# A change to a kernel

A Trainium2 kernel in raw Bass. Each change is traced through the code before it is run; then its result is given, and at the end why.

## The inputs

From the reference program:

~~~python
kernel_name = 'mk_adaln_d1_jaxref_r8_e7a46e'
~~~

The reference program's inputs, by name, type and shape:

~~~text
L0_attn_x: float32 [4, 512, 256]
L0_attn_wq: float32 [2048, 256]
L0_attn_wk: float32 [2048, 256]
L0_attn_wv: float32 [2048, 256]
L0_attn_wo: float32 [256, 2048]
L0_attn_q_norm_w: float32 [128]
L0_attn_k_norm_w: float32 [128]
L0_attn_rope_cos: float32 [256, 64]
L0_attn_rope_sin: float32 [256, 64]
L0_ffn_gate_weight: float32 [64, 256]
L0_ffn_Wg: float32 [64, 176, 256]
L0_ffn_Wu: float32 [64, 176, 256]
L0_ffn_Wd: float32 [64, 256, 176]
L0_ffn_Sg: float32 [352, 256]
L0_ffn_Su: float32 [352, 256]
L0_ffn_Sd: float32 [256, 352]
L0_c: float32 [4, 256]
L0_wmod: float32 [256, 1536]
~~~

## The kernel

This version passes the check below. Parts that the changes do not touch are left out, as marked.

~~~python
from contextlib import ExitStack
import concourse.bass as bass
from concourse import mybir
F32 = mybir.dt.float32
I32 = mybir.dt.int32
U32 = mybir.dt.uint32
F32R = mybir.dt.float32r
ALU = mybir.AluOpType
ACT = mybir.ActivationFunctionType
X = mybir.AxisListType.X
P = 128
B, T, D = 4, 512, 256
TT = T // P
NT = B * TT
NTOK = B * T
KC = D // P
H, DH = 16, 128
CAP = 50.0
E, M = 64, 176
MC = 88
MS = 352
K, NG, GS, TG = 6, 8, 8, 3
C = 96
# ... lines 24 to 41 stand in the diff
SPREAD = {9: (0, 3), 10: (3, 4), 11: (7, 4), 12: (11, 1), 13: (12, 4), 14: (16, 4), 15: (20, 4)}
def build(nc, x, wqkv, wo, qkw, cossin, ct, wmod, gate, sgu, sd, wgu, wd, out):
    with ExitStack() as ctx:
        def sb(name, shape, dt=F32):
            return ctx.enter_context(nc.sbuf_tensor(name, shape, dt))
        def sem(name):
            return ctx.enter_context(nc.semaphore(name))
        ps = ctx.enter_context(nc.psum_tensor("ps", [P, 8, 512], F32))
        h2_d = nc.dram_tensor("h2_rows", (NTOK, D), F32, kind="Internal").ap()
        buf_d = nc.dram_tensor("slot_rows", (E * C, RW), F32, kind="Internal").ap()
# ... lines 52 to 58 stand in the diff
        modt = sb("modt", [P, 4, B])
        w95 = sb("w95", [P, NT, E])
        ident = sb("ident", [P, P])
        neghalf = sb("neghalf", [P, 8])
        gates = sb("gates", [P, KC, E])
        wge = sb("wge", [P, GEARLY, KC, 2 * M])
        wde = sb("wde", [MR, EARLY, 2, D])
        warena = sb("warena", [P, KC * H * 3 * DH])
        wq = warena[:].rearrange("p (k h c) -> p k h c", k=KC, h=H)
        wos = sb("wos", [P, H, D])
        arena2 = sb("arena2", [P, 8704])
        at = [0]
        def part(n):
# ... lines 72 to 86 stand in the diff
        lrow = sb("lrow", [E, RW])
        lidx = sb("lidx", [E, 1], I32)
        sq = part(TT * 2 * DH).rearrange("p (i c d) -> p i c d", i=TT, c=2)
        qn = part(TT * DH).rearrange("p (i d) -> p i d", i=TT)
        kr = part(TT * DH).rearrange("p (i d) -> p i d", i=TT)
        on = part(TT * DH).rearrange("p (i d) -> p i d", i=TT)
        ot = part(T)
        yacc = part(TT * D).rearrange("p (i d) -> p i d", i=TT)
# ... lines 95 to 97 left out
        rat = [at[0] - KC * 6 * D - 6 * D]
        def again(shape, dt=F32):
# ... lines 100 to 112 left out
        h2s = again([KC, T])
# ... lines 114 to 139 left out
        sc = sb("sc", [P, KC, B])
# ... lines 141 to 149 stand in the diff
        acts = warena[:, 2560:2560 + NACT * T].rearrange("p (m t) -> p m t", m=NACT)
        sg = warena[:, 5120:5120 + 2 * T].rearrange("p (a t) -> p a t", a=2)
        h2t = warena[:, half:half + B * KC * T].rearrange("p (b k t) -> p b k t", b=B, k=KC)
        sds = wos[:, 8:11, :]
        w95t = warena[0:E, 2 * NT * D:2 * NT * D + NTOK]
        o95 = vx[0:E, 0:D]
        lastf = vx[0:E, D:D + 1]
        o95g = pay[:].rearrange("p i d -> p (i d)")[0:E, 0:B * D].rearrange("p (b d) -> p b d", b=B)
# ... lines 158 to 186 stand in the diff
        trir = sb("trir", [P, P], F32R)
# ... lines 188 to 192 left out
        iotae = sb("iotae", [P, E])
# ... lines 194 to 209 stand in the diff
        ys = [sem(f"ys{a}") for a in range(NACC)]
        o95s = [sem(f"o95s{i}") for i in range(ORING)]
        acc_in = [sem(f"acc_in{b}") for b in range(B)]
        block = ctx.enter_context(nc.Block())
        sflat = ps[:, 4:7, :].rearrange("p a c -> p (a c)")
        yps = ps[:, 4:6, :].rearrange("p a (u d) -> p (a u) d", d=D)
        def cnt(b, n):
            return b * H + (n + 1)
        def head(n):
            return n % H if isinstance(n, int) else n
        def some(count):
            return not (isinstance(count, int) and count <= 0)
# ... lines 222 to 235 left out
        def _(sp):
# ... lines 237 to 243 left out
            sp.dma_start(css[:], cossin).then_inc(s["ld_small"], 16)
            sp.dma_start(wq[:, :, nf:H, :], wqkv[:, :, nf:H, :]).then_inc(s["ld_wqkv"], 16)
# ... lines 246 to 262 stand in the diff
            def rows_of(b):
                sp.dma_start(rcur[:].rearrange("p c d -> p (c d)"),
                             mod_d[b, 0:3, :].rearrange("c d -> (c d)").unsqueeze(0).to_broadcast([P, 3 * D])).then_inc(s["rows_in"], 16)
# ... lines 266 to 271 stand in the diff
                sp.dma_start(h2_rows[:, bass.ds(b, 1)].squeeze(1), pay[:, :, 0:D]).then_inc(s["h2_out"], 16)
# ... lines 273 to 280 left out
            sp.wait_ge(s["wl_rdy"], cnt(B - 1, 7))
# ... lines 282 to 333 stand in the diff
            for b in range(B):
                sp.wait_ge(s["cmb"], b + 1)
                sp.dma_start(out[b * T:(b + 1) * T].rearrange("(i p) d -> p i d", p=P), xs[:, b * TT:(b + 1) * TT, :]).then_inc(s["outd"], 16)
            sp.wait_ge(s["outd"], 16 * B)
# ... lines 338 to 345 stand in the diff
            pool.wait_ge(s["consts"], 3)
            pool.affine_select(out=ident[:], in_=ident[:], compare_op=ALU.not_equal, fill=1.0, base=0,
                               pattern=[[-1, P]], channel_multiplier=1).then_inc(s["consts"], 1)
# ... lines 349 to 355 stand in the diff
            pool.memset(lrow[:, D + 1:D + K], 0.0).then_inc(s["lrow_rdy"], 1)
            pool.iota(lrow[:, D + K:TOK], pattern=[[0, K]], base=0, channel_multiplier=1, allow_small_or_imprecise_dtypes=True).then_inc(s["lrow_rdy"], 1)
# ... lines 358 to 360 left out
            pool.iota(iota96[:], pattern=[[C, E]], base=0, channel_multiplier=0, allow_small_or_imprecise_dtypes=True).then_inc(s["consts"], 1)
            pool.iota(iotat[:], pattern=[[P, NT]], base=0, channel_multiplier=1, allow_small_or_imprecise_dtypes=True).then_inc(s["consts"], 1)
# ... lines 363 to 381 stand in the diff
                d = prob[:, OFF[3]:OFF[3] + P]
                pool.affine_select(out=d, in_=d, compare_op=ALU.is_ge, fill=0.0, base=0,
# ... lines 384 to 389 left out
            def period(b, p):
# ... lines 391 to 396 left out
                first, many = SPREAD[p] if static and p in SPREAD and has_before(b) else (0, 0)
# ... lines 398 to 401 left out
                    norms(b, p + 2)
# ... lines 403 to 416 stand in the diff
                for p in range(SIDE, H):
# ... lines 418 to 429 left out
            pool.indirect_dma_start(lrow[:, 0:D], None, h2_d, bass.IndirectOffsetOnAxis(ap=lidx[:, 0:1], axis=0),
                                    bounds_check=NTOK - 1, oob_is_err=False).then_inc(s["last_gat"], 16)
            for i in range(TT // 2, TT):
# ... lines 433 to 444 stand in the diff
            act_ = nc.scalar.activation
            a.wait_ge(s["ld_c"], 16)
# ... lines 447 to 471 left out
            def cap(b, n):
                for q, (j, w) in ((1, (0, 512)), (2, (1, 384)), (2, (3, 128)), (3, (2, 256))):
                    a.wait_ge(s["s_rdy"], 3 * cnt(b, n) + (q - 3))
                    act_(prob[:, OFF[j]:OFF[j] + w], sflat[:, OFF[j]:OFF[j] + w], ACT.Tanh,
                         scale=rn[:, bass.ds(head(n), 1), TT + j:TT + j + 1].squeeze(1)).then_inc(s["capped"], 1)
            def exps(b, n):
                a.wait_ge(s["capped"], 4 * cnt(b, n))
# ... lines 479 to 485 stand in the diff
                a.wait_ge(s["qt_ps"], cnt(b, n))
                act_(qth[:], ps[:, 2, :], ACT.Copy).then_inc(s["qth_rdy"], 1)
# ... lines 488 to 497 left out
            def period(b, p):
                static = isinstance(p, int)
                cap(b, p)
                if some(cnt(b, p - 1)):
# ... lines 502 to 507 stand in the diff
                if isinstance(p, int) and p == 4 and has_before(b):
# ... lines 509 to 538 left out
            def shared_silu(j):
                mw = MSC[j % 3][1]
                a.wait_ge(s["sg_ps"], j + 1)
# ... lines 542 to 547 stand in the diff
            shared_silu(2)
# ... lines 549 to 560 left out
            def e_orow(e, base):
                a.wait_ge(s["dn_ps"], base + e + 1)
# ... lines 563 to 602 stand in the diff
                v.wait_ge(s["aggr"], TT * (l + 1))
# ... lines 604 to 612 left out
            def h_low(b):
                for k in range(KC):
                    v.wait_ge(s["h_high"], KC * b + k + 1)
                    tt(htl[:, k, :], full[:, k, :], hth[:, k, :].bitcast(F32), ALU.subtract).then_inc(s["ht_rdy"], 1)
            def weights_low(b, n):
# ... lines 618 to 634 stand in the diff
            def h2_modulated(b):
                v.wait_ge(s["xn_rdy"], TT * (ln2(b) + 1))
# ... lines 637 to 643 stand in the diff
                ins.then_inc(s["hmod"], 2)
# ... lines 645 to 657 left out
            def qk_t(b, n):
                v.wait_ge(s["qth_rdy"], cnt(b, n))
                tt(qtl[:], ps[:, 2, :], qth[:].bitcast(F32), ALU.subtract).then_inc(s["qt_rdy"], 1)
# ... lines 661 to 673 stand in the diff
                nc.vector.reciprocal(rden[:, 0:3], o3[:, :, DH]).then_inc(s["den_rdy"], 1)
                nc.vector.reciprocal(rden[:, 3:4], ps[:, 6, 256 + DH:257 + DH]).then_inc(s["den_rdy"], 1)
# ... lines 676 to 689 left out
                    v.wait_ge(s["rt"], STEPS * b + rt[0])
# ... lines 691 to 702 stand in the diff
                rt[0] = 0
# ... lines 704 to 714 left out
            def route_experts(b):
                max8(b, w8, tmp, K)
# ... lines 717 to 723 stand in the diff
                step(b, tt(pay[:, :, D:D + K], w8[:, :, 0:K], e3(rs, K), ALU.mult), False)
                step(b, cp(pay[:, :, TOK].bitcast(I32), iotat[:, bass.ds(b * TT, TT)]), False)
# ... lines 726 to 758 left out
            def rows_clamped():
                v.wait_ge(s["clamp"], 3)
                ts(mrow[:, 0:4:3, :], mrow[:, 0:4:3, :], 0.25, None, ALU.max).then_inc(s["clamp"], 1)
                v.wait_ge(s["clamp"], 4)
# ... lines 763 to 770 stand in the diff
                    if p == 1:
# ... lines 772 to 844 left out
            for b in range(B - 1):
                for p in range(SIDE, H):
                    period(b, p)
                for p in range(SIDE):
                    period(b + 1, p)
# ... lines 850 to 870 stand in the diff
                    v.wait_ge(s["x_shared"], b)
                tt(shr[:, 2 * q:2 * q + 2, :], ps[:, 4 + q, :].rearrange("p (i d) -> p i d", i=2),
                   rgb[:, b:b + 1, :].to_broadcast([P, 2, D]), ALU.mult).then_inc(s["shr_rdy"], 1)
            def shared_res(b):
                v.wait_ge(s["shr_rdy"], 2 * b + 2)
                xb = xs[:, b * TT:(b + 1) * TT, :]
                tt(xb, xb, shr, ALU.add).then_inc(s["x_shared"], 1)
            def shared_add(b):
# ... lines 879 to 884 stand in the diff
            ln_stats(ln2(B - 1), B - 1)
# ... lines 886 to 917 left out
            shared_mul(10)
# ... lines 919 to 928 stand in the diff
                tt(act[:, e % 2], ps[0:C, 1 + e % 2, M:2 * M], gact[:, e % 2], ALU.mult).then_inc(s["act_rdy"], 1)
            def e_act_t(e, base):
                v.wait_ge(s["tr2_ps"], base + e + 1)
                cp(actt[:, e % 2], ps[0:MC, 3, 0:2 * C].rearrange("p (m c) -> p m c", m=2)).then_inc(s["actt_rdy"], 1)
            def e_period(e, base):
# ... lines 934 to 959 stand in the diff
            sums_added(0)
            last_added(2)
# ... lines 962 to 966 left out
        def _(pe):
# ... lines 968 to 1004 left out
            def qk_t(b, n):
                pe.wait_ge(s["q_scaled"], cnt(b, n))
                pe.wait_ge(s["v_copied"], cnt(b, n))
                for i in range(TT):
                    last = pe.transpose(ps[:, 2, i * P:(i + 1) * P], qn[:, i, :], ident[:])
                last.then_inc(s["qt_ps"], 1)
                for i in range(TT):
                    last = pe.transpose(ps[:, 3, i * P:(i + 1) * P], kr[:, i, :], ident[:])
                last.then_inc(s["kt_ps"], 1)
# ... lines 1014 to 1022 stand in the diff
                        pe.wait_ge(s["rows_sb"], 1)
                    for m, (kp, qp) in enumerate(((kth, qth), (kth, qtl), (ktl, qth))):
                        last = mm(sflat[:, OFF[j]:OFF[j] + w], kp[:, j * P:(j + 1) * P], qp[:, T - w:T], start=(m == 0), stop=(m == 2))
                    if j != 1:
                        last.then_inc(s["s_rdy"], 1)
            def o_t(b, n):
                pe.wait_ge(s["o_normed"], 2 * cnt(b, n))
                for i in range(TT):
                    last = pe.transpose(ps[:, 7, i * P:(i + 1) * P], on[:, i, :], ident[:])
# ... lines 1032 to 1040 stand in the diff
                    pe.wait_ge(s["ot_rdy"], cnt(b, n - 1))
# ... lines 1042 to 1124 left out
            for b in range(B - 1):
                for p in range(SIDE, H):
                    period(b, p)
                for p in range(SIDE):
                    period(b + 1, p)
# ... lines 1130 to 1136 stand in the diff
                if b > 0:
                    pe.wait_ge(s["shr_rdy"], 2 * b)
                for q in qs:
                    for i in range(2 * q, 2 * q + 2):
                        for m, (m0, mw) in enumerate(MSC):
                            last = mm(ps[:, 4 + q, (i % 2) * D:(i % 2 + 1) * D], acts[0:mw, (3 * b + m) % NACT, i * P:(i + 1) * P], sds[0:mw, m, :],
                                      start=(m == 0), stop=(m == 2))
# ... lines 1144 to 1150 stand in the diff
            router(B - 1)
# ... lines 1152 to 1167 left out
            shared_up(11)
# ... lines 1169 to 1175 stand in the diff
                last.then_inc(s["tr1_ps"], 1)
# ... lines 1177 to 1219 left out
def kernel(**inputs):
# ... lines 1221 to 1247 left out
    for name, v in arrays.items():
        feed[f"in_{name}"] = c(v)
        args.append(nc.dram_tensor(f"in_{name}", v.shape, F32, kind="ExternalInput").ap())
    args.append(nc.dram_tensor("out_0", (NTOK, D), F32, kind="ExternalOutput").ap())
# ... lines 1252 to 1254 left out
~~~

## The check

Each version is built for the chip and then run in the instruction-level simulator with its race detector on. The run must end, and the outputs must be finite and agree with the reference within bounds. A version can fail by a data race, a semaphore race, a deadlock, NaN or inf, wrong values, a read of memory that it has not written, or a refusal by the build. The simulator fills memory that was never written with NaN and refuses most reads of bytes that still belong to an earlier tile.

## Change 1, to the kernel above

~~~diff
--- before.py
+++ after.py
@@ -24,18 +24,21 @@
 MSC = [(0, 128), (128, 128), (256, 96)]
 OFF = [0, 512, 1024, 896]
 PW = 1536
-GEARLY = 7
+GEARLY = 5
 EARLY = 4
-RING = 13
-ORING = 4
+RING = 18
+CUTS = ((38, 4), (50, 3), (64, 2))
+ORING = 5
 XR = 8
+TR = 16
+LEAD = 6
 MR = 96
 AHEAD = 7
 SIDE = 12
 STEPS = 61
 TOK = D + 2 * K
 RW = TOK + 1
-NACC = 2
+NACC = 4
 NACT = 5
 SKIP = 8192.0
 NOTOK = 4096
@@ -52,7 +55,6 @@
         h2t_d = nc.dram_tensor("h2_transposed", (B, P, KC * T), F32, kind="Internal").ap()
         acc_d = [nc.dram_tensor(f"acc{a}", (NTOK, D), F32, kind="Internal").ap() for a in range(NACC)]
         mod_d = nc.dram_tensor("mod_rows", (B, 4, D), F32, kind="Internal").ap()
-        o95_d = nc.dram_tensor("last_rows", (E, D), F32, kind="Internal").ap()
         xs = sb("xs", [P, NT, D])
         rcur = sb("rcur", [P, 3, D])
         rgb = sb("rgb", [P, B, D])
@@ -72,15 +74,9 @@
             v = arena2[:, at[0]:at[0] + n]
             at[0] += n
             return v
-        hth = sb("hth", [P, KC, T], F32R)
-        htl = sb("htl", [P, KC, T], F32R)
-        wh = sb("wh", [P, KC, 3 * DH], F32R)
-        wl = sb("wl", [P, KC, 3 * DH], F32R)
         xn = sb("xn", [P, TT, D])
-        qth = sb("qth", [P, T], F32R)
-        qtl = sb("qtl", [P, T], F32R)
-        kth = sb("kth", [P, T], F32R)
-        ktl = sb("ktl", [P, T], F32R)
+        woh = sb("woh", [P, D], F32R)
+        wol = sb("wol", [P, D], F32R)
         prob = sb("prob", [P, PW])
         vx = sb("vx", [P, 4 * TT * (DH + 1)])
         pay = sb("pay", [P, TT, RW])
@@ -141,9 +137,7 @@
         bst = sb("bst", [P, TT, 6])
         mv = sb("mv", [P, TT, 2])
         rstd = sb("rstd", [P, TT])
-        holdp = sb("holdp", [P, 5])
         warm = sb("warm", [P, 1])
-        holdv = sb("holdv", [P, 8])
         half = H * 3 * DH
         sgus = warena[:, 0:KC * 2 * MS].rearrange("p (k u m) -> p k u m", k=KC, u=2)
         shr = warena[:, 1536:1536 + TT * D].rearrange("p (i d) -> p i d", i=TT)
@@ -158,29 +152,18 @@
         xg = arena2[:, 0:XR * RW].rearrange("p (u d) -> p u d", u=XR)
         xgt = h2s.rearrange("p k t -> p (k t)")[:, 0:2 * KC * C].rearrange("p (u k c) -> p u k c", u=2, k=KC)
         gact = h2s.rearrange("p k t -> p (k t)")[0:C, 2 * KC * C:2 * KC * C + 2 * M].rearrange("p (u m) -> p u m", u=2)
-        wcol = h2s.rearrange("p k t -> p (k t)")[0:C, 2 * KC * C + 2 * M:2 * KC * C + 2 * M + XR * (2 + K)].rearrange("p (u c) -> p u c", u=XR)
+        wcol = h2s.rearrange("p k t -> p (k t)")[0:C, 2 * KC * C + 2 * M:2 * KC * C + 2 * M + TR * (2 + K)].rearrange("p (u c) -> p u c", u=TR)
+        tokc = h2s.rearrange("p k t -> p (k t)")[0:C, 2 * KC * C + 2 * M + TR * (2 + K):2 * KC * C + 2 * M + TR * (3 + K)].bitcast(I32)
         xnf = xn[:].rearrange("p i d -> p (i d)")
         act = xnf[0:C, 0:2 * M].rearrange("p (u m) -> p u m", u=2)
         actt = xnf[0:MC, 512:512 + 4 * C].rearrange("p (u m c) -> p u m c", u=2, m=2)
-        orow = wos[0:C, 0:ORING, :]
+        orow = [wos[0:C, c, :] for c in (0, 1, 2, 3, 15)]
         late = XR * RW
-        def gu_place(v):
-            return v.rearrange("p (k m) -> p k m", k=KC)
-        def wd_place(v):
-            return v.rearrange("p (m d) -> p m d", m=2)
-        GW, DW, tail = 2 * KC * M, 2 * D, half + 4096
-        wgus = [wge[:, u] for u in range(GEARLY)]
-        wgus += [gu_place(prob[:, u * GW:(u + 1) * GW]) for u in range(2)]
-        wgus += [gu_place(arena2[:, late + u * GW:late + (u + 1) * GW]) for u in range(2)]
-        wgus += [gu_place(warena[:, tail + u * GW:tail + (u + 1) * GW]) for u in range(2)]
-        wds = [wde[:, u] for u in range(EARLY)]
-        wds += [wd_place(vx[0:MR, (u + 1) * DW:(u + 2) * DW]) for u in range(3)]
-        wds += [wos[0:MR, c:c + 2, :] for c in (4, 6, 11, 13)]
-        wds += [wd_place(arena2[0:MR, late + 2 * GW:late + 2 * GW + DW]), wd_place(warena[0:MR, tail + 2 * GW:tail + 2 * GW + DW])]
-        assert late + 2 * GW + DW <= 4096 and len(wgus) == RING and len(wds) == RING
-        accs = [warena[:, a * NT * D:(a + 1) * NT * D].rearrange("p (i d) -> p i d", i=NT) for a in range(NACC)]
+        accs = [warena[:, NT * D:2 * NT * D].rearrange("p (i d) -> p i d", i=NT), wos[:],
+                warena[:, 0:NT * D].rearrange("p (i d) -> p i d", i=NT)]
+        accs.append(accs[0])
         def acc_of(e):
-            return e % NACC
+            return e % next(n for cut, n in CUTS if e < cut)
         def adds(a, e):
             return 16 * sum(acc_of(n) == a for n in range(e))
         tri = sb("tri", [P, P])
@@ -194,16 +177,50 @@
         iota96 = sb("iota96", [P, E])
         iotat = sb("iotat", [P, NT], I32)
         iotat1 = sb("iotat1", [P, NT])
-        zrow = sb("zrow", [P, D])
-        names = """ld_x0 ld_wq0 ld_x ld_c ld_wmod ld_wmod2 ld_small ld_wqkv ld_wo ld_gate ld_sh consts fills zeros tables
+        heads = ctx.enter_context(ExitStack())
+        def hb(name, shape):
+            return heads.enter_context(nc.sbuf_tensor(name, shape, F32R))
+        hth = hb("hth", [P, KC, T])
+        htl = hb("htl", [P, KC, T])
+        wh = hb("wh", [P, KC, 3 * DH])
+        wl = hb("wl", [P, KC, 3 * DH])
+        qth = hb("qth", [P, T])
+        qtl = hb("qtl", [P, T])
+        kth = hb("kth", [P, T])
+        ktl = hb("ktl", [P, T])
+        oth = hb("oth", [P, T])
+        otl = hb("otl", [P, T])
+        heads.close()
+        late_gu = [sb("late_h", [P, KC * T]), sb("late_l", [P, KC * T]), sb("late_wh", [P, KC * 3 * DH]), sb("late_wl", [P, KC * 3 * DH])]
+        late_wd = [sb(f"late_t{i}", [P, T]) for i in range(6)]
+        def gu_place(v):
+            return v.rearrange("p (k m) -> p k m", k=KC)
+        def wd_place(v):
+            return v.rearrange("p (m d) -> p m d", m=2)
+        GW, DW, tail = 2 * KC * M, 2 * D, half + 4096
+        wgus = [wge[:, u] for u in range(GEARLY)]
+        wgus += [gu_place(arena2[:, rat[0] + u * GW:rat[0] + (u + 1) * GW]) for u in range(2)]
+        wgus += [gu_place(m[:, 0:GW]) for m in late_gu]
+        wgus += [gu_place(warena[:, tail + u * GW:tail + (u + 1) * GW]) for u in range(2)]
+        wgus += [gu_place(prob[:, u * GW:(u + 1) * GW]) for u in range(2)]
+        wgus += [gu_place(arena2[:, late + u * GW:late + (u + 1) * GW]) for u in range(2)]
+        wgus += [gu_place(rcur[:].rearrange("p c d -> p (c d)")[:, 0:GW])]
+        wds = [wde[:, u] for u in range(EARLY)]
+        wds += [wos[0:MR, c:c + 2, :] for c in (4, 6, 11, 13)]
+        wds += [wd_place(m[0:MR, :]) for m in late_wd[0:4]]
+        wds += [wd_place(vx[0:MR, (u + 1) * DW:(u + 2) * DW]) for u in range(3)]
+        wds += [wd_place(m[0:MR, :]) for m in late_wd[4:6]]
+        wds += [wd_place(arena2[0:MR, late + 2 * GW:late + 2 * GW + DW])]
+        assert late + 2 * GW + DW <= 4096 and rat[0] + 2 * GW <= 8704 and len(wgus) == RING and len(wds) == RING
+        names = """ld_x0 ld_wq0 ld_x ld_c ld_wmod ld_wmod2 ld_small ld_wqkv ld_wo ld_gate ld_sh consts fills tables
             silu_c modt_ps rows_ps modt_sb rows_sb clamp mrow_rdy mrow_out rows_in g_rdy
             wh_rdy wl_rdy h_full h_high stats aggr var_eps rstd_rdy xn_rdy hmod xt_ps ht_rdy h2t_out h2_out logit_ps
             qkv_rdy squared k_copied v_copied ss_rdy r_tmp r_rdy q_scaled qt_ps kt_ps qth_rdy kth_rdy qt_rdy kt_rdy
-            s_rdy sum_inv probs pos_w capped expd p_rdy o_rdy den_rdy o_normed ot_ps ot_rdy y_rdy y_added h2s_rdy x2_rdy
+            s_rdy sum_inv probs pos_w capped expd p_rdy o_rdy den_rdy o_normed ot_ps oth_rdy ot_rdy woh_rdy wol_rdy y_rdy y_added h2s_rdy x2_rdy
             ones_rdy lrow_rdy rt soft rt_exp sel_rdy pos_rdy lastp_rdy lastt_ps slot_rdy tabw tab_free last_in lastp_upd carry pos_used last_gat
             last_out w95_ps w95_sb ld_sh3 ld_sd sg_ps sg_act sa_rdy sdn_ps shr_rdy
             tr1_ps xgt_rdy gu_ps gact_rdy act_rdy tr2_ps actt_rdy dn_ps orow_rdy
-            wcol_rdy x_shared o95_ld o95_g cmb_ps cmb cmb2 outd""".split()
+            wcol_rdy x_shared o95_g cmb_ps cmb cmb2 outd""".split()
         s = {n: sem(n) for n in names}
         xg_in = [sem(f"xg_in{i}") for i in range(XR)]
         w_in = [sem(f"w_in{i}") for i in range(RING)]
@@ -246,17 +263,20 @@
             sp.dma_start(xs[:, TT:NT, :], xr[:, TT:NT, :]).then_inc(s["ld_x"], 16)
             sp.dma_start(wos[:], wo).then_inc(s["ld_wo"], 16)
             sp.dma_start(gates[:], gate).then_inc(s["ld_gate"], 16)
-            for u in range(GEARLY):
-                sp.dma_start(wgus[u], wgu[u]).then_inc(w_in[u], 16)
-            for u in range(EARLY):
-                sp.dma_start(wds[u], wd[u]).then_inc(w_in[u], 16)
+            def gate_ups(us):
+                for u in us:
+                    sp.dma_start(wgus[u], wgu[u]).then_inc(w_in[u], 16)
+            def downs(us):
+                for u in us:
+                    sp.dma_start(wds[u], wd[u]).then_inc(w_in[u], 16)
+            gate_ups(range(GEARLY))
+            downs(range(EARLY))
             sp.wait_ge(s["fills"], 2)
             sp.dma_start(buf_d.rearrange("(a p) c -> p a c", p=P),
                          pay[:, 0, :].unsqueeze(1).to_broadcast([P, E * C // P, RW])).then_inc(s["tables"], 16)
-            sp.wait_ge(s["zeros"], 1)
             for a in range(NACC):
                 sp.dma_start(acc_d[a].rearrange("(i p) d -> p i d", p=P),
-                             zrow[:].unsqueeze(1).to_broadcast([P, NT, D])).then_inc(s["tables"], 16)
+                             pay[:, 0, 0:D].unsqueeze(1).to_broadcast([P, NT, D])).then_inc(s["tables"], 16)
             sp.wait_ge(s["mrow_rdy"], 1)
             sp.dma_start(mod_d, mrow).then_inc(s["mrow_out"], 16)
             sp.wait_ge(s["mrow_out"], 16)
@@ -266,6 +286,7 @@
             rows_of(0)
             sp.dma_start(rgb[:], mod_d[:, 3, :].unsqueeze(0).to_broadcast([P, B, D])).then_inc(s["rows_in"], 16)
             h2_rows = h2_d.rearrange("(b i p) d -> p b i d", b=B, p=P)
+            gate_ups(range(5, 7))
             sp.sem_inc(s["tab_free"], 1)
             def batch_out(b):
                 sp.wait_ge(s["hmod"], 2 * b + 2)
@@ -282,52 +303,67 @@
             sp.wait_ge(s["h2t_out"], 16 * (B - 1))
             sp.dma_start(sgus, sgu).then_inc(s["ld_sh"], 16)
             sp.dma_start(h2t[:, 0:B - 1].rearrange("p b k t -> p b (k t)"), h2t_d[0:B - 1].rearrange("b p n -> p b n")).then_inc(s["ld_sh"], 16)
-            sp.wait_ge(s["y_rdy"], cnt(B - 1, 11))
+            sp.wait_ge(s["y_rdy"], 2 * cnt(B - 1, 11))
             sp.dma_start(sds[:, 0:2, :], sd[0:2 * P, :].rearrange("(m p) d -> p m d", p=P)).then_inc(s["ld_sd"], 16)
             sp.dma_start(sds[0:MS - 2 * P, 2, :], sd[2 * P:MS, :]).then_inc(s["ld_sd"], 16)
+            sp.wait_ge(s["qkv_rdy"], B * H)
+            gate_ups(range(7, 13))
+            sp.wait_ge(s["wol_rdy"], cnt(B - 1, H - 2))
+            downs(range(4, 8))
+            sp.wait_ge(s["s_rdy"], 3 * B * H)
+            downs(range(8, 12))
+            sp.wait_ge(s["o_rdy"], B * H)
+            gate_ups(range(13, 15))
+            downs(range(12, 15))
             sp.wait_ge(s["tabw"], 16 * TT * K * (B - 1))
             sp.sem_inc(s["tab_free"], 1)
+            sp.wait_ge(s["y_rdy"], 2 * B * H)
+            downs(range(15, 17))
+            sp.wait_ge(s["x2_rdy"], 2 * B + 1)
+            gate_ups(range(15, 17))
+            downs(range(17, 18))
             sp.wait_ge(s["hmod"], 2 * B)
             sp.dma_start(h2_rows[:, B - 1], pay[:, :, 0:D]).then_inc(s["h2_out"], 16)
             sp.wait_ge(s["h2s_rdy"], B)
             sp.dma_start(h2t_d[B - 1], h2s.rearrange("p k t -> p (k t)")).then_inc(s["h2t_out"], 16)
             sp.wait_ge(s["h2t_out"], 16 * B)
             sp.dma_start(h2t[:, B - 1].rearrange("p k t -> p (k t)"), h2t_d[B - 1]).then_inc(s["ld_sh3"], 16)
-            sp.wait_ge(s["o_rdy"], B * H)
-            sp.wait_ge(s["y_rdy"], B * H)
-            sp.wait_ge(s["x2_rdy"], 2 * B + 1)
-            for u in range(EARLY, RING):
-                if u >= GEARLY:
-                    sp.dma_start(wgus[u], wgu[u]).then_inc(w_in[u], 16)
-                sp.dma_start(wds[u], wd[u]).then_inc(w_in[u], 16)
+            gate_ups(range(17, 18))
             sp.wait_ge(s["last_gat"], 16)
             sp.wait_ge(s["tables"], 16 * (1 + NACC))
+            for e in range(XR):
+                sp.dma_start(xg[C - 1:C, e, :], lrow[e:e + 1, :]).then_inc(xg_in[e], 16)
             sp.wait_ge(s["tabw"], 16 * NT * K)
-            sp.dma_start(buf_d.rearrange("(e s) c -> e s c", e=E)[:, C - 1, :], lrow[:]).then_inc(s["last_out"], 16)
-            sp.wait_ge(s["last_out"], 16)
             for e in range(XR):
-                sp.dma_start(xg[0:C, e, :], buf_d[e * C:(e + 1) * C, :]).then_inc(xg_in[e], 16)
+                sp.dma_start(xg[0:C - 1, e, :], buf_d[e * C:(e + 1) * C - 1, :]).then_inc(xg_in[e], 16)
+                if e == 0:
+                    sp.dma_start(buf_d.rearrange("(e s) c -> e s c", e=E)[XR:E, C - 1, :], lrow[XR:E, :]).then_inc(s["last_out"], 16)
             def gate_up(e):
                 sp.wait_ge(s["gu_ps"], e + 1)
                 sp.dma_start(wgus[e % RING], wgu[e + RING]).then_inc(w_in[e % RING], 16)
             def down(e):
                 sp.wait_ge(s["dn_ps"], e + 1)
                 sp.dma_start(wds[e % RING], wd[e + RING]).then_inc(w_in[e % RING], 16)
-            def last_row(e):
-                sp.wait_ge(s["orow_rdy"], e + 1)
-                sp.dma_start(o95_d[e:e + 1], orow[C - 1:C, e % ORING, :]).then_inc(o95s[e % ORING], 16)
+            def more_sum(a):
+                sp.wait_ge(ys[a], adds(a, E))
+                for b in range(B):
+                    sp.dma_start(accs[a][:, b * TT:(b + 1) * TT], acc_d[a][b * T:(b + 1) * T].rearrange("(i p) d -> p i d", p=P)).then_inc(acc_in[b], 16)
             for e in range(E + 2):
                 if e + RING < E:
                     gate_up(e)
                 if e >= 2:
                     if e - 2 + RING < E:
                         down(e - 2)
-                    last_row(e - 2)
-            for u in range(ORING):
-                sp.wait_ge(o95s[u], 16 * (E // ORING))
-            sp.dma_start(o95, o95_d).then_inc(s["o95_ld"], 16)
+                if e == 42:
+                    more_sum(3)
+                if e == 53:
+                    sp.wait_ge(s["cmb2"], B)
+                    more_sum(2)
+            sp.wait_ge(s["cmb2"], 2 * B)
             for a in range(2):
                 sp.wait_ge(ys[a], adds(a, E))
+            for u in range(ORING):
+                sp.wait_ge(o95s[u], 16 * len(range(u, E, ORING)))
             for b in range(B):
                 for a in range(2):
                     sp.dma_start(accs[a][:, b * TT:(b + 1) * TT], acc_d[a][b * T:(b + 1) * T].rearrange("(i p) d -> p i d", p=P)).then_inc(acc_in[b], 16)
@@ -338,8 +374,6 @@
             sp.wait_ge(s["h2_out"], 16 * B)
         @block.gpsimd
         def _(pool):
-            def hold(c):
-                pool.tensor_tensor(holdp[:, c:c + 1], neghalf[:, 0:1], neghalf[:, 0:1], ALU.mult)
             pool.memset(ident[:], 0.0).then_inc(s["consts"], 1)
             pool.memset(tri[:], 1.0).then_inc(s["consts"], 1)
             pool.memset(neghalf[:], -0.5).then_inc(s["consts"], 1)
@@ -349,7 +383,6 @@
             pool.affine_select(out=tri[:], in_=tri[:], compare_op=ALU.is_gt, fill=0.0, base=0,
                                pattern=[[1, P]], channel_multiplier=-1).then_inc(s["consts"], 1)
             pool.memset(vx[:], 1.0).then_inc(s["ones_rdy"], 1)
-            pool.memset(zrow[:], 0.0).then_inc(s["zeros"], 1)
             pool.memset(pay[:, :, 0:TOK], 0.0).then_inc(s["fills"], 1)
             pool.memset(pay[:, :, TOK:RW].bitcast(I32), NOTOK).then_inc(s["fills"], 1)
             pool.memset(lrow[:, D:D + 1], 1.0).then_inc(s["lrow_rdy"], 1)
@@ -363,19 +396,16 @@
             pool.iota(iotat1[:], pattern=[[P, NT]], base=1, channel_multiplier=1, allow_small_or_imprecise_dtypes=True).then_inc(s["consts"], 1)
             def ln_rstd(l):
                 pool.wait_ge(s["aggr"], TT * (l + 1))
-                hold(3)
                 pool.tensor_scalar(rstd[:], mv[:, :, 1], 1e-5, None, ALU.add).then_inc(s["var_eps"], 1)
                 pool.wait_ge(s["var_eps"], l + 1)
                 pool.tensor_tensor(rstd[:], rstd[:], neghalf[:, 0:TT], ALU.pow).then_inc(s["rstd_rdy"], 1)
             def norms(b, n):
                 pool.wait_ge(s["ss_rdy"], cnt(b, n))
-                hold(2)
                 pool.tensor_scalar(rtmp[:], ss[:], 1.0 / DH, 1e-6, ALU.mult, ALU.add).then_inc(s["r_tmp"], 1)
                 pool.wait_ge(s["r_tmp"], cnt(b, n))
                 pool.tensor_tensor(rn[:, bass.ds(head(n), 1), :].squeeze(1), rtmp[:], neghalf[:], ALU.pow).then_inc(s["r_rdy"], 1)
             def mask(b, n):
                 pool.wait_ge(s["expd"], cnt(b, n))
-                hold(0 if not isinstance(n, int) or n % 2 else 4)
                 d = prob[:].rearrange("p (a c) -> p a c", a=3)[:, :, 0:P]
                 pool.affine_select(out=d, in_=d, compare_op=ALU.is_ge, fill=0.0, base=0,
                                    pattern=[[0, 3], [1, P]], channel_multiplier=-1).then_inc(s["p_rdy"], 1)
@@ -403,14 +433,13 @@
                 if many:
                     if p < SIDE:
                         pool.wait_ge(s["slot_rdy"], TT * b if p == SIDE - 1 else TT * (b - 1) + (first + min(many, 3) - 1) // K + 1)
-                        hold(1)
                     table(ik[first:first + min(many, 3)])
             ln_rstd(0)
             norms(0, 0)
             norms(0, 1)
             for p in range(2):
                 period(0, p)
-            with pool.Fori(2, SIDE) as p:
+            for p in range(2, SIDE):
                 period(0, p)
             pool.wait_ge(s["tables"], 16 * (1 + NACC))
             for b in range(B - 1):
@@ -433,12 +462,12 @@
                 pool.wait_ge(s["slot_rdy"], TT * (B - 1) + i + 1)
                 table(ik[i * K:(i + 1) * K])
             for e in range(E):
-                pool.wait_ge(xg_in[e % XR], 16 * (e // XR + 1))
+                pool.wait_ge(s["wcol_rdy"], 2 * e + 2)
                 pool.wait_ge(s["orow_rdy"], e + 1)
                 if e >= NACC:
                     pool.wait_ge(ys[acc_of(e)], adds(acc_of(e), e))
-                pool.indirect_dma_start(acc_d[acc_of(e)], bass.IndirectOffsetOnAxis(ap=xg[0:C, e % XR, TOK:TOK + 1].bitcast(I32), axis=0),
-                                        orow[0:C, e % ORING, :], None, bounds_check=NTOK - 1, oob_is_err=False,
+                pool.indirect_dma_start(acc_d[acc_of(e)], bass.IndirectOffsetOnAxis(ap=tokc[:, e % TR:e % TR + 1], axis=0),
+                                        orow[e % ORING], None, bounds_check=NTOK - 1, oob_is_err=False,
                                         compute_op=ALU.add).then_inc(ys[acc_of(e)], 16)
         @block.scalar
         def _(a):
@@ -479,7 +508,11 @@
                 act_(prob[:, 0:1280], prob[:, 0:1280], ACT.Exp, scale=CAP).then_inc(s["expd"], 1)
             def out_t(b, n):
                 a.wait_ge(s["ot_ps"], cnt(b, n))
-                act_(ot, ps[:, 7, :], ACT.Copy).then_inc(s["ot_rdy"], 1)
+                act_(oth[:], ps[:, 7, :], ACT.Copy).then_inc(s["oth_rdy"], 1)
+            def wo_high(b, n):
+                if some(cnt(b, n - 1)):
+                    a.wait_ge(s["y_rdy"], 2 * cnt(b, n - 1))
+                act_(woh[:], wos[:, bass.ds(head(n), 1), :].squeeze(1), ACT.Copy).then_inc(s["woh_rdy"], 1)
             def qk_high(b, n):
                 if some(cnt(b, n - 1)):
                     a.wait_ge(s["s_rdy"], 3 * cnt(b, n - 1))
@@ -502,6 +535,8 @@
                     out_t(b, p - 1)
                 if not (is_last(b) and static and p == H - 1):
                     qk_high(b, p + 1)
+                if some(cnt(b, p - 1)):
+                    wo_high(b, p - 1)
                 exps(b, p)
                 if isinstance(p, int) and p == 3 and has_before(b):
                     h2_static(b - 1)
@@ -542,6 +577,7 @@
                 if j >= 2:
                     a.wait_ge(s["sa_rdy"], j - 1)
                 act_(sg[0:mw, j % 2, :], ps[0:mw, 2 * (j % 2), :], ACT.Silu).then_inc(s["sg_act"], 1)
+            wo_high(B - 1, H - 1)
             shared_silu(0)
             shared_silu(1)
             out_t(B - 1, H - 1)
@@ -563,40 +599,46 @@
                 if e >= ORING:
                     a.wait_ge(ys[acc_of(e - ORING)], adds(acc_of(e - ORING), e - ORING + 1))
                     a.wait_ge(o95s[e % ORING], 16 * (e // ORING))
-                a.wait_ge(s["wcol_rdy"], base + e + 1)
-                act_(orow[:, e % ORING, :], ps[0:C, 4 + e % 2, 0:D], ACT.Copy,
-                     scale=wcol[:, e % XR, 0:1]).then_inc(s["orow_rdy"], 1)
-            def e_rows(e, base):
-                n = e + XR - ORING
-                a.wait_ge(ys[acc_of(e - ORING)], adds(acc_of(e - ORING), e - ORING + 1))
-                a.dma_start(xg[0:C, n % XR, :], buf_d[bass.ds((base + n) * C, C), :]).then_inc(xg_in[n % XR], 16)
+                a.wait_ge(s["wcol_rdy"], 2 * e + 2)
+                act_(orow[e % ORING], ps[0:C, 4 + e % 2, 0:D], ACT.Copy,
+                     scale=wcol[:, e % TR, 0:1]).then_inc(s["orow_rdy"], 1)
+            def e_last_row(e):
+                a.wait_ge(s["orow_rdy"], e + 1)
+                a.dma_start(o95[e:e + 1, :], orow[e % ORING][C - 1:C, :]).then_inc(o95s[e % ORING], 16)
+            def e_rows(n):
+                if n == XR:
+                    a.wait_ge(s["last_out"], 16)
+                a.wait_ge(s["wcol_rdy"], 2 * (n - XR) + 2)
+                a.dma_start(xg[0:C, n % XR, :], buf_d[n * C:(n + 1) * C, :]).then_inc(xg_in[n % XR], 16)
             def e_period(e, base):
                 if e == 0 and isinstance(base, int):
                     e_xgt(0, 0)
                 if not (isinstance(base, int) and base + e + 1 >= E):
                     e_xgt(e + 1, base)
                 e_silu(e, base)
+                if e >= 3:
+                    e_last_row(e - 3)
                 if not (isinstance(base, int) and base + e < 2):
                     e_orow(e - 2, base) if e >= 2 or isinstance(base, int) else e_orow(e - 2 + XR, base - XR)
-                if ORING <= e < E - (XR - ORING):
-                    e_rows(e, base)
+                if XR <= e + LEAD < E:
+                    e_rows(e + LEAD)
             for e in range(E):
                 e_period(e, 0)
+            e_last_row(E - 3)
             e_orow(E - 2, 0)
+            e_last_row(E - 2)
             e_orow(E - 1, 0)
+            e_last_row(E - 1)
             for q in range(4):
                 a.wait_ge(s["w95_ps"], q + 1)
                 act_(w95t[:, q * T:(q + 1) * T], ps[0:E, (6 + q) % 8, :], ACT.Copy).then_inc(s["w95_sb"], 1)
         @block.vector
         def _(v):
             tt, ts, cp = nc.vector.tensor_tensor, nc.vector.tensor_scalar, nc.vector.tensor_copy
-            def hold(c):
-                nc.vector.memset(holdv[:, c:c + 1], 0.0)
             def ln_stats(l, b):
                 for i in range(TT):
                     nc.vector.bn_stats(bst[:, i, :], xs[:, bass.ds(b * TT + i, 1), :].squeeze(1)).then_inc(s["stats"], 1)
                 v.wait_ge(s["stats"], TT * (l + 1))
-                hold(1)
                 for i in range(TT):
                     nc.vector.bn_aggr(mv[:, i, :], bst[:, i, :]).then_inc(s["aggr"], 1)
             def ln_norm(l, b):
@@ -618,17 +660,15 @@
                 v.wait_ge(s["wh_rdy"], cnt(b, n))
                 tt(wl[:], wq[:, :, bass.ds(head(n), 1), :].squeeze(2), wh[:].bitcast(F32), ALU.subtract).then_inc(s["wl_rdy"], 1)
             def x_attended(b):
-                v.wait_ge(s["y_added"], cnt(b, H - 1))
+                v.wait_ge(s["y_added"], 2 * cnt(b, H - 1))
                 v.wait_ge(s["rows_in"], 16 * (b + 2))
                 tt(yacc, yacc, rcur[:, 0:1, :].to_broadcast([P, TT, D]), ALU.mult).then_inc(s["x2_rdy"], 1)
                 v.wait_ge(s["x2_rdy"], 2 * b + 1)
                 xb = xs[:, bass.ds(b * TT, TT), :]
                 tt(xb, xb, yacc, ALU.add).then_inc(s["x2_rdy"], 1)
                 v.wait_ge(s["x2_rdy"], 2 * b + 2)
-                hold(0)
             def h2_scaled(b):
                 v.wait_ge(s["aggr"], TT * (ln2(b) + 1))
-                hold(6)
                 for i in range(TT):
                     nc.vector.scalar_tensor_tensor(out=xn[:, i, :], in0=xs[:, bass.ds(b * TT + i, 1), :].squeeze(1), scalar=mv[:, i, 0:1],
                                                    in1=rcur[:, 2, :], op0=ALU.subtract, op1=ALU.mult).then_inc(s["xn_rdy"], 1)
@@ -637,7 +677,6 @@
                 v.wait_ge(s["rstd_rdy"], ln2(b) + 1)
                 v.wait_ge(s["tables"], 16 * (1 + NACC))
                 v.wait_ge(s["tab_free"], b + 1)
-                hold(7)
                 for i in range(TT):
                     ins = nc.vector.scalar_tensor_tensor(out=pay[:, i, 0:D], in0=xn[:, i, :], scalar=rstd[:, i:i + 1],
                                                          in1=rcur[:, 1, :], op0=ALU.mult, op1=ALU.add)
@@ -661,13 +700,21 @@
                 v.wait_ge(s["kth_rdy"], cnt(b, n))
                 nc.vector.scalar_tensor_tensor(out=ktl[:], in0=ps[:, 3, :], scalar=g[:, bass.ds(head(n), 1)], in1=kth[:].bitcast(F32),
                                                op0=ALU.mult, op1=ALU.subtract).then_inc(s["kt_rdy"], 1)
+            def out_low(b, n):
+                v.wait_ge(s["oth_rdy"], cnt(b, n))
+                tt(otl[:], ps[:, 7, :], oth[:].bitcast(F32), ALU.subtract).then_inc(s["ot_rdy"], 1)
+            def wo_low(b, n):
+                v.wait_ge(s["woh_rdy"], cnt(b, n))
+                tt(wol[:], wos[:, bass.ds(head(n), 1), :].squeeze(1), woh[:].bitcast(F32), ALU.subtract).then_inc(s["wol_rdy"], 1)
             def y_add(b, n):
-                v.wait_ge(s["y_rdy"], cnt(b, n))
-                if isinstance(n, int) and n == 0:
-                    cp(yacc, yps).then_inc(s["y_added"], 1)
-                    return
-                v.wait_ge(s["y_added"], cnt(b, n - 1))
-                tt(yacc, yps, yacc, ALU.add).then_inc(s["y_added"], 1)
+                for q in range(2):
+                    ya, yp = yacc[:, 2 * q:2 * q + 2, :], yps[:, 2 * q:2 * q + 2, :]
+                    v.wait_ge(s["y_rdy"], 2 * cnt(b, n) + (q - 1))
+                    if isinstance(n, int) and n == 0:
+                        cp(ya, yp).then_inc(s["y_added"], 1)
+                    else:
+                        v.wait_ge(s["y_added"], 2 * cnt(b, n - 1) + (q - 1))
+                        tt(ya, yp, ya, ALU.add).then_inc(s["y_added"], 1)
             def o_norm(b, n):
                 v.wait_ge(s["o_rdy"], cnt(b, n))
                 o3 = ps[:, 7, 0:3 * (DH + 1)].rearrange("p (i d) -> p i d", i=3)
@@ -691,12 +738,10 @@
             def e3(ap, n):
                 return ap.unsqueeze(2).to_broadcast([P, TT, n])
             def max8(b, v8, src, keep):
-                hold(2)
                 for i in range(TT):
                     step(b, nc.vector.max(v8[:, i, :], src[:, i, :]), i == TT - 1)
                 step(b, nc.vector.memset(v8[:, :, keep:8], -1.0))
             def taken(b, c, out, v8, src):
-                hold(c)
                 for i in range(TT):
                     step(b, nc.vector.match_replace(out[:, i, :], v8[:, i, :], src[:, i, :], -1.0), i == TT - 1)
             def route_soft(b):
@@ -717,7 +762,6 @@
                 taken(b, 5, left, w8, tmp)
                 ts(selr[:], left, 0.0, None, ALU.is_lt).then_inc(s["sel_rdy"], 1)
             def route_counts(b):
-                hold(3)
                 for i in range(TT):
                     step(b, nc.vector.max_index(ei[:, i, :], w8[:, i, :], tmp[:, i, :]), i == TT - 1)
                 step(b, cp(pay[:, :, D + K:TOK], ei[:, :, 0:K]))
@@ -763,8 +807,12 @@
                 nc.vector.scalar_tensor_tensor(out=mrow[:, 0:4:3, :], in0=sign, scalar=-1.0, in1=mrow[:, 0:4:3, :],
                                                op0=ALU.add, op1=ALU.mult).then_inc(s["mrow_rdy"], 1)
             def period(b, p):
+                if some(cnt(b, p - 1)):
+                    out_low(b, p - 1)
                 if not (is_last(b) and isinstance(p, int) and p == H - 1):
                     qk_t(b, p + 1)
+                if some(cnt(b, p - 1)):
+                    wo_low(b, p - 1)
                 if not has_before(b) and isinstance(p, int) and p < 2:
                     rows_signed() if p == 0 else rows_clamped()
                 if isinstance(p, int) and has_before(b):
@@ -850,21 +898,20 @@
             for p in range(SIDE, H):
                 period(B - 1, p)
             def x_most(b):
-                v.wait_ge(s["y_added"], cnt(b, H - 2))
+                v.wait_ge(s["y_added"], 2 * cnt(b, H - 2))
                 xb = xs[:, b * TT:(b + 1) * TT, :]
                 v.wait_ge(s["rows_in"], 16 * (b + 2))
                 tt(yacc, yacc, rcur[:, 0:1, :].to_broadcast([P, TT, D]), ALU.mult).then_inc(s["x2_rdy"], 1)
                 v.wait_ge(s["x2_rdy"], 2 * b + 1)
                 tt(xb, xb, yacc, ALU.add).then_inc(s["x2_rdy"], 1)
             def x_last(b):
-                v.wait_ge(s["y_rdy"], cnt(b, H - 1))
+                v.wait_ge(s["y_rdy"], 2 * cnt(b, H - 1))
                 v.wait_ge(s["x2_rdy"], 2 * b + 2)
                 xb = xs[:, b * TT:(b + 1) * TT, :]
-                tt(yacc, yps, rcur[:, 0:1, :].to_broadcast([P, TT, D]), ALU.mult).then_inc(s["y_added"], 1)
-                v.wait_ge(s["y_added"], cnt(b, H - 1))
+                tt(yacc, yps, rcur[:, 0:1, :].to_broadcast([P, TT, D]), ALU.mult).then_inc(s["y_added"], 2)
+                v.wait_ge(s["y_added"], 2 * cnt(b, H - 1))
                 tt(xb, xb, yacc, ALU.add).then_inc(s["x2_rdy"], 1)
                 v.wait_ge(s["x2_rdy"], 2 * b + 3)
-                hold(0)
             def shared_half(b, q):
                 v.wait_ge(s["sdn_ps"], 2 * b + (q + 1))
                 if b > 0:
@@ -879,6 +926,8 @@
                 shared_half(b, 0)
                 shared_half(b, 1)
                 shared_res(b)
+            wo_low(B - 1, H - 1)
+            out_low(B - 1, H - 1)
             x_most(B - 1)
             shared_mul(1)
             x_last(B - 1)
@@ -919,10 +968,11 @@
             shared_mul(11)
             shared_add(3)
             def e_weight(e):
-                v.wait_ge(xg_in[e % XR], 16 * (e // XR + 1))
-                nc.vector.scalar_tensor_tensor(out=wcol[:, e % XR, 2:2 + K], in0=xg[0:C, e % XR, D + K:TOK], scalar=float(e),
+                v.wait_ge(xg_in[e % XR], 16 * (e // XR + 2))
+                cp(tokc[:, e % TR:e % TR + 1], xg[0:C, e % XR, TOK:TOK + 1].bitcast(I32)).then_inc(s["wcol_rdy"], 1)
+                nc.vector.scalar_tensor_tensor(out=wcol[:, e % TR, 2:2 + K], in0=xg[0:C, e % XR, D + K:TOK], scalar=float(e),
                                                in1=xg[0:C, e % XR, D:D + K], op0=ALU.is_equal, op1=ALU.mult,
-                                               accum_out=wcol[:, e % XR, 0:1]).then_inc(s["wcol_rdy"], 1)
+                                               accum_out=wcol[:, e % TR, 0:1]).then_inc(s["wcol_rdy"], 1)
             def e_mul(e, base):
                 v.wait_ge(s["gact_rdy"], base + e + 1)
                 v.wait_ge(s["gu_ps"], base + e + 1)
@@ -934,26 +984,42 @@
                 e_mul(e, base)
                 if not (isinstance(base, int) and base + e < 1):
                     e_act_t(e - 1, base)
+            def more_scaled(a, b):
+                sl = slice(b * TT, (b + 1) * TT)
+                v.wait_ge(acc_in[b], 16 * (4 - a))
+                tt(accs[a][:, sl], accs[a][:, sl], rgb[:, b:b + 1, :].to_broadcast([P, TT, D]), ALU.mult).then_inc(s["cmb2"], 1)
+            def more_added(a, b):
+                sl = slice(b * TT, (b + 1) * TT)
+                if b == 0:
+                    v.wait_ge(s["x_shared"], B * (4 - a))
+                v.wait_ge(s["cmb2"], B * (3 - a) + b + 1)
+                tt(xs[:, sl], xs[:, sl], accs[a][:, sl], ALU.add).then_inc(s["x_shared"], 1)
             def last_added(b):
                 sl = slice(b * TT, (b + 1) * TT)
                 v.wait_ge(s["cmb_ps"], b + 1)
-                if b == 0:
-                    v.wait_ge(s["x_shared"], B)
+                v.wait_ge(s["x_shared"], 2 * B + b + 1)
                 tt(xs[:, sl], xs[:, sl], ps[:, 2 * b:2 * b + 2, :].rearrange("p a (u d) -> p (a u) d", d=D), ALU.add).then_inc(s["x_shared"], 1)
             def sums_added(b):
                 sl = slice(b * TT, (b + 1) * TT)
-                v.wait_ge(acc_in[b], 32)
+                v.wait_ge(acc_in[b], 64)
                 tt(accs[0][:, sl], accs[0][:, sl], accs[1][:, sl], ALU.add).then_inc(s["cmb2"], 1)
-                v.wait_ge(s["cmb2"], 2 * b + 1)
+                v.wait_ge(s["cmb2"], 2 * B + 2 * b + 1)
                 tt(accs[0][:, sl], accs[0][:, sl], rgb[:, b:b + 1, :].to_broadcast([P, TT, D]), ALU.mult).then_inc(s["cmb2"], 1)
-                v.wait_ge(s["cmb2"], 2 * b + 2)
-                v.wait_ge(s["x_shared"], B + b + 1)
+                v.wait_ge(s["cmb2"], 2 * B + 2 * b + 2)
+                v.wait_ge(s["x_shared"], 3 * B + b + 1)
                 tt(xs[:, sl], xs[:, sl], accs[0][:, sl], ALU.add).then_inc(s["cmb"], 1)
+            e_weight(0)
             for e in range(E):
                 e_period(e, 0)
-                e_weight(e)
+                if e + 1 < E:
+                    e_weight(e + 1)
+                for a, first in ((3, 45), (2, E - 2 * B)):
+                    if first <= e < first + 2 * B:
+                        n = e - first
+                        more_added(a, n // 2) if n % 2 else more_scaled(a, n // 2)
             e_act_t(E - 1, 0)
-            v.wait_ge(s["o95_ld"], 16)
+            for u in range(ORING):
+                v.wait_ge(o95s[u], 16 * len(range(u, E, ORING)))
             tt(o95g, o95.unsqueeze(1).to_broadcast([E, B, D]), rgb[0:E], ALU.mult).then_inc(s["o95_g"], 1)
             last_added(0)
             last_added(1)
@@ -1014,9 +1080,9 @@
             def scores(b, n):
                 pe.wait_ge(s["qt_rdy"], cnt(b, n))
                 pe.wait_ge(s["kt_rdy"], cnt(b, n))
-                if some(cnt(b, n - 2)):
-                    pe.wait_ge(s["y_added"], cnt(b, n - 2))
                 for j, w in ((0, 512), (1, 384), (3, 128), (2, 256)):
+                    if j < 2 and some(cnt(b, n - 2)):
+                        pe.wait_ge(s["y_added"], 2 * cnt(b, n - 2) + (j - 1))
                     if j == 2 and some(cnt(b, n - 1)):
                         pe.wait_ge(s["o_normed"], 2 * cnt(b, n - 1))
                     elif j == 2:
@@ -1032,9 +1098,12 @@
                 last.then_inc(s["ot_ps"], 1)
             def proj(b, n):
                 pe.wait_ge(s["ot_rdy"], cnt(b, n))
-                for i in range(TT):
-                    last = mm(yps[:, i, :], ot[:, i * P:(i + 1) * P], wos[:, bass.ds(head(n), 1), :].squeeze(1), start=True, stop=True)
-                last.then_inc(s["y_rdy"], 1)
+                pe.wait_ge(s["wol_rdy"], cnt(b, n))
+                for i in range(TT):
+                    for m, (op, wp) in enumerate(((oth, woh), (oth, wol), (otl, woh))):
+                        last = mm(yps[:, i, :], op[:, i * P:(i + 1) * P], wp[:], start=(m == 0), stop=(m == 2))
+                    if i % 2:
+                        last.then_inc(s["y_rdy"], 1)
             def pv(b, n):
                 pe.wait_ge(s["p_rdy"], 2 * cnt(b, n))
                 if some(cnt(b, n - 1)):
@@ -1130,7 +1199,7 @@
             for p in range(SIDE, H):
                 period(B - 1, p)
             o_t(B - 1, H - 1)
-            pe.wait_ge(s["y_added"], cnt(B - 1, H - 2))
+            pe.wait_ge(s["y_added"], 2 * cnt(B - 1, H - 2))
             proj(B - 1, H - 1)
             def shared_down(b, qs=(0, 1)):
                 pe.wait_ge(s["sa_rdy"], b * 3 + 3)
@@ -1144,7 +1213,7 @@
                     last.then_inc(s["sdn_ps"], 1)
             shared_up(2)
             shared_up(3)
-            pe.wait_ge(s["y_added"], cnt(B - 1, H - 1))
+            pe.wait_ge(s["y_added"], 2 * cnt(B - 1, H - 1))
             h2_t(B - 1)
             pe.wait_ge(s["ld_sd"], 32)
             shared_down(0, (0,))
@@ -1169,7 +1238,7 @@
             shared_down(3)
             pe.wait_ge(s["shr_rdy"], 2 * B)
             def tr1(e):
-                pe.wait_ge(xg_in[e % XR], 16 * (e // XR + 1))
+                pe.wait_ge(xg_in[e % XR], 16 * (e // XR + 2))
                 pe.wait_ge(s["xgt_rdy"], e)
                 for k in range(KC):
                     last = pe.transpose(ps[:, 0, k * C:(k + 1) * C], xg[0:C, e % XR, k * P:(k + 1) * P], ident[0:C, 0:C])
~~~

### Trace

1. Hunks in order.
   - Constants: GEARLY 5, RING 18, ORING 5, NACC 4, plus CUTS, TR, LEAD.
   - o95_d is removed. The F32R tiles move into an inner stack `heads`, and woh/wol are added.
   - holdp, holdv and zrow are removed. wcol gets TR slots and tokc is new. orow becomes a list. accs are views of warena and wos.
   - The late_* tiles are allocated after `heads.close()`. The wgus/wds places are rebuilt.
   - SP: new prefetch points, split loads of xg row 95, more_sum, final sums.
   - Pool: holds removed, Fori becomes range, scatter indices come from tokc.
   - ACT: oth, wo_high, e_last_row, e_rows. DVE: out_low, wo_low, halved y_add, e_weight, more_scaled, more_added.
   - PE: three-term proj, per-bank y_added waits, tr1 count.

2. Places and sizes. GW = 704, DW = 512, RW = 269. wgus holds 5+2+4+2+2+2+1 = 18. wds holds 4+4+4+3+2+1 = 18. rcur has 768 floats, at least 704. late+2*704+512 = 2152+1920 = 4072, inside 4096. wcol starts at 736 and takes 128, and tokc takes 864..880, inside h2s's 1024. vx slots end at 2048 of 2064. wge shrinks by 5632 bytes and zrow by 1024, while woh, wol, oth and otl add 6144 bytes. There is no growth, so no full sum is needed.

3. Do the late tiles overwrite live head tiles? The allocation order and sizes repeat: hth/late_h 1024, htl/late_l 1024, wh/wl 768 each, then six of 512. Slots 7..12 wait on `qkv_rdy` 64, after the last reads of hth, htl, wh, wl and of wq. The tail 10240..11648 begins where h2t ends. Slots 8..11 of wds (qth..ktl) wait on `s_rdy` 192, the last j=2 matmuls. Slots 15, 16 (oth, otl) wait on `y_rdy` 128. Each guard follows the last reader.

4. wos and the other prefetches. `wol_rdy` at cnt(3,14) = 63 means heads 4..14 were read by both ACT (woh_rdy first) and DVE, so slots 4, 6, 11, 13 are free. sds covers 8..10 after head 11. prob and vx slots wait on `o_rdy` 64. arena2 slots 15, 16 and wd 17 wait on `x2_rdy` 9 (2*3+3), after yacc's last read. rcur waits on hmod 8. Slots 5, 6 are filled early at rat[0], behind `mrow_out`. The arena there held `mrow` and `sign`, and the lines that place them are left out. The assert fixes the range above every `again` tile.

5. Projection. oth is written by ACT after ot_ps, otl by DVE after oth_rdy. proj waits `ot_rdy` and `wol_rdy`, so all four operands are ready. woh(n) waits y_rdy 2*cnt(n-1); wol waits woh_rdy; so neither is overwritten while proj(n-1) reads it. pv's `ot_rdy` wait now comes from DVE, the second reader of bank 7, and covers ACT too. The two readers of bank 7 are ordered by oth_rdy.

6. PSUM groups in proj: i = 0, 1 share bank 4. Each start clears the bank's bits, but the first group is complete by then, so no partial sum is lost. The Trainium skill (PSUM) says only open groups suffer. y_rdy goes odd after bank 4 and even after bank 5. For n = 0, y_add waits 1 then 2, reading banks 4 then 5. scores j=0 waits y_added 2c-1 (bank 4) and j=1 waits 2c (bank 5); j=3 shares bank 5. x_last increments by 2, reaching 128.

7. Can the new waits form a cycle? In period p ACT runs cap(p), out_t(p-1), qk_high(p+1), wo_high(p-1). DVE runs out_low(p-1), qk_t(p+1), wo_low(p-1), the same order. wo_high(p-1) needs proj(p-2), one period earlier. At the first trip cnt(0,-1) = 0 skips both. PE needs its qk_t(p+1) ahead of proj(p-1); the period body is left out, so this one order stays unproved. At the tail, wo_high(15) precedes the silus, and out_low(15) precedes x_most. proj(15) waits for y_added of head 14, which needs wol(14), issued in period 15.

8. xg counts. Slots 0..7 receive two DMAs, 32 in all, and the wait is 16*(0+2). Expert 8 reaches 48 = 16*(1+2). Row 95 and rows 0..94 are disjoint. e_rows(8) waits last_out. e_rows(n) runs in ACT period n-6, after e_xgt(n-5), so transpose n-8 is done, and wcol_rdy covers DVE's reads. n runs 8..63.

9. tokc and wcol slot reuse at e+16: xg for e+16 is issued in ACT period e+10, after e_orow(e+8), which waited for scatter e+3 and in turn all earlier scatters. The slot is free. The index copy is int32 with values at most 4096, exact in fp32.

10. Scatter. acc_of cycles by 4 below 38, 3 below 50, 2 after. adds counts earlier users exactly. Each scatter waits for the previous one on its acc: e = 38 goes to acc 2, waiting for the 9 scatters 2, 6, ..., 34, 144. Accumulates never overlap on the same acc. orow[e%5] waits for ys of e-5 and o95s 16*(e//5). e_last_row(e-3) is issued before e_orow(e-2), so no self-wait arises. The final counts are 13 for u ≤ 3 and 12 for u = 4.

11. Sums. more_sum(3) at e = 42 needs scatter 35; SP has already seen gu_ps 43, and warena 4096..8192 is past its shared-expert use. DVE scales and adds at 45..52. more_sum(2) needs cmb2 4 and scatter 47; DVE uses it at 56..63. acc_in goes 16, 32, 64. x_shared goes 4, 8, 12; last_added waits 9+b; sums_added waits 13+b. The accs[0] load waits cmb2 8, after all acc-3 adds on DVE. The accs[1] load into wos waits for both last scatters, so wds in wos are read out, and for the o95 copies.

12. Zeroing from pay: fills 2 is waited first, and DVE overwrites pay only after tables 80, all five DMAs. The removed holds wrote only holdp/holdv and carried no semaphore; the real waits remain.

13. Weighing: every counted handshake agrees. The riskiest access is the aliased late tiles, closed by qkv_rdy 64, s_rdy 192 and y_rdy 128. What remains is the unseen PE order around proj and the early arena prefetch. The forecast is that the version passes.

Verdict before the run: it passes the check (chance of passing: 75 in 100).

### Result

The version passed the check. It also gave the right result on a Trainium2 chip.

## Why change 1 passed

A near version failed with a semaphore race:

~~~text
SemaphoreRace: SP (I-363) increments semaphore 252:acc_in2 from 16 to 32 and is not ordered after DVE (I-6755)'s wait for it >= 16, which can be met by SP (I-350) (incremented it to 16) and also by this update: on hardware the wait may pass after either.
~~~

From that version to this one:

~~~diff
--- before.py
+++ after.py
@@ -28,5 +28,5 @@
 EARLY = 4
 RING = 18
-CUTS = ((40, 4), (52, 3), (64, 2))
+CUTS = ((38, 4), (50, 3), (64, 2))
 ORING = 5
 XR = 8
@@ -355,8 +355,10 @@
                     if e - 2 + RING < E:
                         down(e - 2)
-                if e == 44:
+                if e == 42:
                     more_sum(3)
-                if e == 55:
+                if e == 53:
+                    sp.wait_ge(s["cmb2"], B)
                     more_sum(2)
+            sp.wait_ge(s["cmb2"], 2 * B)
             for a in range(2):
                 sp.wait_ge(ys[a], adds(a, E))
@@ -1012,6 +1014,6 @@
                 if e + 1 < E:
                     e_weight(e + 1)
-                for a, first, many in ((3, 47, 8), (2, E - 6, 6)):
-                    if first <= e < first + many:
+                for a, first in ((3, 45), (2, E - 2 * B)):
+                    if first <= e < first + 2 * B:
                         n = e - first
                         more_added(a, n // 2) if n % 2 else more_scaled(a, n // 2)
@@ -1020,6 +1022,4 @@
                 v.wait_ge(o95s[u], 16 * len(range(u, E, ORING)))
             tt(o95g, o95.unsqueeze(1).to_broadcast([E, B, D]), rgb[0:E], ALU.mult).then_inc(s["o95_g"], 1)
-            more_scaled(2, 3)
-            more_added(2, 3)
             last_added(0)
             last_added(1)
~~~

The easiest break is `acc_in[b]`, one semaphore reused for three rounds. `more_sum(3)` takes it to 16, `more_sum(2)` to 32, the final loads to 64. SP's next increment of the count must be ordered after DVE's `v.wait_ge(acc_in[b], 16 * (4 - a))` or after the increments that this wait counted.

`ys[2]` does not prove DVE's waits for 16 on `acc_in2` and `acc_in3`, and for e of 48 and above SP's loop has no `gu_ps` or `dn_ps` wait left. Here `sp.wait_ge(s["cmb2"], B)` stands before `more_sum(2)`. The four `more_scaled(3, b)` bring `cmb2` to 4, each after its wait for 16. Then `sp.wait_ge(s["cmb2"], 2 * B)` puts the waits for 32 before the final loads. The first four `cmb2` increments need `acc_in` only at 16 and the next four only at 32, so neither SP wait depends on a load behind it and no cycle forms.

The near version lacked both waits. Its message names SP (I-363) raising `acc_in2` from 16 to 32, unordered after DVE (I-6755)'s wait for 16: by the counts in the code, `more_sum(2)` against `more_scaled(3, 2)`. The message names the wait's side of this rule. The second wait's absence was not reported by itself. The moved `CUTS`, 42/45 and 53/56 points let all eight acc-2 DVE steps end at e = 63, before the tail.

The trace in hindsight. The forecast was right. Step 11 decided it: it recorded that `more_sum(2)` needs `cmb2` 4 and that the final loads need 8, and its counts (scatters 35 and 47, `acc_in` 16, 32, 64, `x_shared` 4, 8, 12) recount correctly. It used the waits for data order and did not ask whether each `acc_in` increment follows DVE's earlier wait or the increments that this wait counted, which is the real risk.

Step 4 is false in "The assert fixes the range above every `again` tile": the assert bounds only the upper end, `rat[0] + 2 * GW <= 8704`; the start comes from `rat[0]`, whose advance is left out.

Step 7 (PE order of `proj` and `qk_t`) and step 4 (readers before the early prefetch) rested on left-out lines; the passing run settles both for the checker, and the chip result was right.

To carry over. When a change reuses one DMA semaphore for several rounds of loads, check that the issuing queue waits for proof that the consumer's wait of the previous round has passed, or that the increments which that wait counted have landed, before it issues the next increment; a wait that covers only the data's producer does not give that order.
